# A change to a kernel

A Trainium2 kernel in Tile. Each change is traced through the code before it is run; then its result is given, and at the end why.

## The inputs

From the reference program:

~~~python
kernel_name = 'mk_adj_preln_d2_adj_256_86b661'
~~~

The reference program's inputs, by name, type and shape:

~~~text
x: float32 [3327, 256]
adj: float32 [3327, 3327]
L0_gnn_weight: float32 [256, 256]
L0_gnn_weight_u: float32 [4, 64, 1]
L0_gnn_weight_v: float32 [4, 64, 1]
L0_gnn_bias: float32 [1, 256]
L0_gnn_proj_w: float32 [256, 256]
L0_gnn_proj_b: float32 [256]
L1_gnn_W1: float32 [64, 256]
L1_gnn_W2: float32 [64, 64]
L1_gnn_W3: float32 [64, 256]
L1_gnn_U1: float32 [2, 256, 256]
L1_gnn_U2: float32 [2, 256, 256]
L1_gnn_ln_g: float32 [256]
L1_gnn_ln_b: float32 [256]
~~~

## The kernel

This version passes the check below. Parts that the changes do not touch are left out, as marked.

~~~python
from contextlib import ExitStack
import numpy as np
import concourse.bass as bass
import concourse.tile as tile
from concourse import mybir
from concourse.masks import make_identity
from concourse._compat import with_exitstack
FP = mybir.dt.float32
FR = mybir.dt.float32r
F8 = mybir.dt.float8e4
BF = mybir.dt.bfloat16
U32 = mybir.dt.uint32
# ... lines 13 to 16 left out
DRAM = bass.MemoryType.DRAM
P = 128
D = 256
DC = D // P
H = 4
O = D // H
# ... lines 23 to 25 left out
SLOPE = 0.2
# ... lines 27 to 45 left out
def kernel_body(
# ... lines 47 to 52 left out
    weight_u: bass.AP,
    weight_v: bass.AP,
    bias: bass.AP,
# ... lines 56 to 63 left out
    ln_b: bass.AP,
    out: bass.AP,
):
    nc = tc.nc
    N = x.shape[0]
# ... lines 69 to 75 stand in the diff
    small = ctx.enter_context(tc.tile_pool(name="small", bufs=3))
    dram = ctx.enter_context(tc.tile_pool(name="dram", bufs=1, space=DRAM))
    x1_d = dram.tile([N, D], FP, name="x1_d")
    z_d = dram.tile([N, D], FP, name="z_d")
    h_d = dram.tile([N, D], FP, name="h_d")
    r_d = dram.tile([N, D], FP, name="r_d")
    p_d = dram.tile([N, D], FP, name="p_d")
# ... lines 83 to 89 stand in the diff
    ident_r = const.tile([P, P], FR, name="ident_r")
    nc.vector.tensor_copy(ident_r, ident)
    mhalf = const.tile([P, 1], FP, name="mhalf")
    nc.vector.memset(mhalf, -0.5)
    one = const.tile([P, 1], FP, name="one")
    nc.vector.memset(one, 1.0)
    DX = D + 2
    wqk = const.tile([P, DC, 2 * DA], FP, name="wqk")
    def in_traced_order(begin):
        last = {}
        for ins in nc.cur_bb.bb.instructions[begin:]:
            if ins.engine not in ORDERED:
                continue
            if ins.engine in last:
                tc.add_manual_dep(
                    ins,
                    last[ins.engine].name,
# ... lines 107 to 111 left out
            last[ins.engine] = ins
    E = mybir.EngineType
    ORDERED = (E.PE, E.DVE, E.Activation, E.Pool)
    def move_rows(queue, dst, src, pn):
# ... lines 116 to 123 stand in the diff
        st = small.tile([P, 6], FP, tag="ln_st", name="ln_st")
        nc.vector.bn_stats(st[:pn], src[:pn])
        mv = small.tile([P, 2], FP, tag="ln_mv", name="ln_mv")
        nc.vector.bn_aggr(mv[:pn], st[:pn])
# ... lines 128 to 134 left out
    def hi_and_lo(qk, p, i, s):
        pn, at = rows(i), centres[:, s : s + 1]
        if i == 0:
            nc.vector.tensor_reduce(at[DA:], p[DA:, :32], AX.X, ALU.add)
            nc.vector.tensor_scalar(at[DA:], at[DA:], -1.0 / 32, None, ALU.mult)
        nc.scalar.activation(qk[:, 0, :pn], p[:, :pn], AF.Identity, bias=at)
        yield
        nc.vector.scalar_tensor_tensor(
            qk[:, 1, :pn], p[:, :pn], at, qk[:, 0, :pn].bitcast(FP), ALU.add, ALU.subtract
        )
    def queries_and_keys(xt, i, s, ptag, keys):
        pn = rows(i)
        pq = ps.tile([P, P], FP, tag=ptag, name="pq", bufs=3)
        for c in range(DC):
            nc.tensor.matmul(
                pq[:, :pn], wqk[:, c, :], xt[:, c, :pn], start=(c == 0), stop=(c == DC - 1)
            )
        yield
        t = small.tile([P, 2, P], FR, tag="qk", name="qk", bufs=1)
# ... lines 154 to 158 left out
        if keys:
            take_keys(keys, t, i)
        yield
    def new_keys(pool):
        k_sb = pool.tile([2 * DA, N + 1], FR, tag="k_sb", name="k_sb")
# ... lines 164 to 199 stand in the diff
            )
    def take_keys(keys, qk, i):
        for v in range(2):
            nc.sync.dma_start(
# ... lines 204 to 212 stand in the diff
        if part == 1:
            nc.vector.tensor_scalar(
                k_sb[:, N:], mean[:, :1], mean[:, 1:], 1.0 / N, ALU.add, ALU.mult
            )
    EARLY = NT - 2
    def load_u(pool):
        u_sb = pool.tile([P, DC, 2, D], FP, name="u_sb")
# ... lines 220 to 226 left out
    for j, v in enumerate((ROOT, -ROOT, float(np.e), -1.0, FAR, -FAR)):
# ... lines 228 to 231 left out
    right = kept.enter_context(tc.tile_pool(name="right", bufs=1, side="right"))
    pq = right
    res = right.tile([P, NT, D], FP, tag="xa", name="res")
    xf0 = new_graph(right)
    keys = new_keys(right)
    first_traced = len(nc.cur_bb.bb.instructions)
    with ExitStack() as l0:
        p0 = l0.enter_context(tc.tile_pool(name="p0", bufs=1))
        pa = l0.enter_context(tc.tile_pool(name="pa", bufs=2))
        ps = l0.enter_context(tc.tile_pool(name="ps1", bufs=1, space=PSUM))
        def bank(k, shape):
            return ps.tile(shape, FP, tag=f"b{k}", name="pt")
        if NF < NT:
            nc.gpsimd.memset(res[:, NF, :], 0.0)
        def load_x(g0, g1):
            if g0 < min(g1, NF):
                nc.sync.dma_start(
                    out=res[:, g0 : min(g1, NF), :],
                    in_=x[g0 * P : min(g1, NF) * P, :].rearrange("(t p) d -> p t d", p=P),
                )
            if NF < g1:
# ... lines 253 to 260 stand in the diff
        load_x(4, 8)
        badd = row_of(p0, bias, "badd", nc.gpsimd)
        pb = row_of(pa, proj_b, "pb", nc.gpsimd, tag="xu")
        for g0 in range(8, NT, 4):
            load_x(g0, min(g0 + 4, NT))
        w1_sb = p0.tile([P, DC, DA], FP, name="w1_sb")
        nc.scalar.dma_start(out=w1_sb, in_=w1t.rearrange("(c p) a -> p c a", p=P))
        w2_sb = p0.tile([DA, DA], FP, name="w2_sb")
        nc.scalar.dma_start(out=w2_sb, in_=w2t)
        nc.scalar.dma_start(out=wqk[:, :, DA:], in_=w3t.rearrange("(c p) a -> p c a", p=P))
        sup = p0.tile([P, NT, D], FP, name="sup")
        cf = p0.tile([P, NT, H], FP, name="cf")
        eas = p0.tile([P, NT, H], FP, name="eas")
        mv = p0.tile([P, NT, 2], FP, name="mv")
# ... lines 275 to 281 stand in the diff
                st = small.tile([P, 6], FP, tag="ln_st", name="st")
                nc.vector.bn_stats(st, res[:, i, :])
                nc.vector.bn_aggr(mv[:, i, :], st)
            g, n = nc.gpsimd, slice(g0, g1)
            g.tensor_scalar(rs[:, n], mv[:, n, 1], EPS, None, ALU.add)
            g.tensor_tensor(rs[:, n], rs[:, n], mhalf.to_broadcast([P, g1 - g0]), ALU.pow)
            g.tensor_tensor(nmr[:, n], mv[:, n, 0], rs[:, n], ALU.mult)
            g.tensor_scalar(nmr[:, n], nmr[:, n], -1.0, None, ALU.mult)
        normed, turned, made = {}, {}, {}
        def normalize(i):
            normed[i] = hn = pa.tile([P, D], FP, tag="x1", name="hn")
            nc.scalar.activation(
                hn, res[:, i, :], AF.Relu, bias=nmr[:, i : i + 1], scale=rs[:, i : i + 1]
            )
        def turn(i, k):
            hn = normed.pop(i)
            pt = bank(k, [P, 512])
            for c in range(DC):
# ... lines 300 to 306 stand in the diff
            hT, pt = turned.pop(i)
            f1, f2, pw = pt[:, D : D + H], pt[:H, D + H : D + H + P], bank(k, [P, 2, D])
            for c in range(DC):
                nc.tensor.matmul(f1, hT[:, c], wuv[:, c, 0], start=(c == 0), stop=(c == DC - 1))
            for c in range(DC):
# ... lines 312 to 340 stand in the diff
                sup[:, i].rearrange("p (h o) -> p h o", h=H),
                pw[:, 0].rearrange("p (h o) -> p h o", h=H),
                eas[:, i].unsqueeze(2).to_broadcast([P, H, O]), ALU.mult,
            )
            t = pa.tile([P, D], FP, tag="xu", name="t")
            nc.vector.tensor_add(t, pw[:, 1], res[:, i])
            nc.vector.tensor_add(res[:, i], t, badd)
        class Out:
            def __init__(r, i, ot, t0):
                r.i, r.pn, r.n0, r.ot, r.t0 = i, rows(i), i * P, ot, t0
            def divide(r, k):
                r.pt = bank(k, [P, HP + 1, P])
                for v in range(HP + 1):
                    nc.tensor.transpose(
                        r.pt[: r.pn, v, :], r.ot[:, v, r.t0 : r.t0 + r.pn], ident
                    )
            def normalize(r):
                pn, i, pt = r.pn, r.i, r.pt
                rden = small.tile([P, H], FP, tag="rden", name="rden")
                nc.vector.tensor_scalar(rden[:pn], pt[:pn, HP, ::QP], 1.0 / BIG, None, ALU.max)
                nc.vector.reciprocal(rden[:pn], rden[:pn])
                x1 = pa.tile([P, D], FP, tag="x1", name="x1")
                for h in range(H):
                    hs = slice(h * O, (h + 1) * O)
                    q0 = (h % 2) * O
                    nc.vector.scalar_tensor_tensor(
                        x1[:pn, hs], pt[:pn, h // 2, q0 : q0 + O], rden[:pn, h : h + 1],
# ... lines 368 to 373 stand in the diff
                nc.vector.bn_aggr(m[:pn, :2], st[:pn])
                g = nc.gpsimd
# ... lines 376 to 385 stand in the diff
                for c in range(DC):
# ... lines 387 to 393 stand in the diff
                pq = bank(k, [P, P])
                for c in range(DC):
                    nc.tensor.matmul(
# ... lines 397 to 403 stand in the diff
            def take_keys(r):
                for _ in r.split:
# ... lines 406 to 411 stand in the diff
                )
            def graph(r, k):
                pn, i = r.pn, r.i
                r.pu = pu = bank(k, [P, 2, D])
                for c in range(DC):
# ... lines 417 to 429 stand in the diff
                ones_of_graph(xf0, i, i + 1)
                for v in range(2):
# ... lines 432 to 440 stand in the diff
            normalize(i)
        for c in range(DC):
            for v, row in enumerate((u_row, v_row)):
                t = pa.tile([P, D], FP, tag="x1", name="wx")
                nc.vector.tensor_mul(t, wcat[:, c, 0, :], row)
                nc.vector.tensor_reduce(
                    wuv[:, c, v], t.rearrange("p (h o) -> p h o", h=H), AX.X, ALU.add
                )
        nc.vector.tensor_add(badd, badd, pb)
        turn(0, 6)
        for i in range(AHEAD):
# ... lines 452 to 459 stand in the diff
        for c in range(DC):
            nc.tensor.transpose(pt[:DA, c, :], w1_sb[:, c, :], ident)
        nc.scalar.copy(w1n, pt[:DA])
        pt = bank(2, [P, DC, DA])
        for c in range(DC):
            nc.tensor.matmul(pt[:, c, :], w1n[:, c, :], w2_sb, start=True, stop=True)
        nc.scalar.copy(wqk[:, :, :DA], pt)
        def weigh(j, at, b, cn, *heads):
# ... lines 468 to 478 stand in the diff
            for m, acc in enumerate(accs[p]):
                mn = min(512, cn - 512 * m)
                for q in range(2):
                    h = 2 * p + q
                    nc.tensor.matmul(
                        acc[q * O : (q + 1) * O, :mn], sup[:pj, j, h * O : (h + 1) * O],
                        ws[h][:pj, 512 * m : 512 * m + mn], start=(j == 0), stop=(j == NT - 1),
                    )
        def sum_weights(accs, j):
            pj = rows(j)
            for m, acc in enumerate(accs[HP]):
                mn = min(512, cn - 512 * m)
                for h in range(H):
                    nc.tensor.matmul(
                        acc[h * QP : (h + 1) * QP, :mn],
                        eas[:pj, j, h : h + 1].to_broadcast([pj, QP]),
                        ws[h][:pj, 512 * m : 512 * m + mn], start=(j == 0), stop=(j == NT - 1),
# ... lines 496 to 513 stand in the diff
                accs = [[bank(len(half) * p + m, [P, 512]) for m in half] for p in range(HP + 1)]
            at = ats.pop((b, j))
            if step + 3 < len(order):
                load_adj(*order[step + 3])
            move_rows(
                nc.gpsimd, adj_r[j * P : j * P + rows(j), c0 : c0 + cn], at[:, :cn], rows(j)
            )
            i = j + AHEAD
            weigh(j, at, b, cn, 0, 1)
            if b == 0 and AHEAD < i <= NT:
# ... lines 524 to 526 left out
            for f in on_dve.pop(step, ()):
                f()
            weigh(j, at, b, cn, 2, 3)
            if b == 0 and i + 2 < NT:
                normalize(i + 2)
            sum_features(accs, j, 0)
            if b == 0 and i < NT:
                features(i, 7)
            for f in on_pe.pop(step, ()):
                f()
            sum_features(accs, j, 1)
            if b == 0 and i + 1 < NT:
                turn(i + 1, 6)
# ... lines 540 to 548 stand in the diff
                    nc.sync.dma_start(
                        out=ug[:, :, n, :],
# ... lines 551 to 571 stand in the diff
                        (a + (4 if last else 3), lambda r=r, kb=kb: r.keys(kb)),
                        (g, lambda r=r, kc=kc: r.graph(kc)),
# ... lines 574 to 596 stand in the diff
    def load_nodes(xa, s, g):
        for t0, t1 in ((4 * g, min(4 * g + 4, NF)), (max(4 * g, NF), min(4 * g + 4, NT))):
            if t0 < t1:
                n0, n1 = t0 * P, min(t1 * P, N)
                p = min(P, n1 - n0)
                move_rows(
                    nc.sync, xa[:, t0:t1], xa_d[s][n0:n1].rearrange("(t p) d -> p t d", p=p), p
                )
    def graph(i, s, xf, ends):
        pn, n0 = rows(i), i * P
        acc = ps.tile([P, DX], FP, tag="accr", name="accr")
        dx = D if s else DX
        for g in range(NG):
            c0 = 4 * g
            a = pw.tile([P, 4, P], FR, tag="adjt", name="adjt", bufs=ADJ)
            cn = min(4, NT - c0)
            nf = min(cn, NF - c0)
            nc.sync.dma_start(
                out=a[:, :nf, :pn].bitcast(FP),
                in_=adj_r[c0 * P : (c0 + nf) * P, n0 : n0 + pn].rearrange("(c p) n -> p c n", p=P),
            )
            if nf < cn:
                move_rows(
                    nc.sync, a[:, nf, :pn].bitcast(FP), adj_r[NF * P :, n0 : n0 + pn], rows(NF)
                )
            if g == 3:
                while ends:
                    ends.pop(0)[1]()
                ad = pw.tile([P, D], FP, tag="ad", name="ad", bufs=1)
                move_rows(nc.sync, ad, (z_d if s else p_d)[n0 : n0 + pn], pn)
            todo = [(a[: rows(c0 + j), j, :pn], c0 + j) for j in range(cn)]
            if g == 0:
# ... lines 629 to 635 stand in the diff
                yield
        def add():
            if s == 0:
                nc.vector.reciprocal(rdeg[:pn, i : i + 1], acc[:pn, D : D + 1])
            nc.vector.scalar_tensor_tensor(
                ad[:pn], acc[:pn, :D], rdeg[:pn, i : i + 1], ad[:pn], ALU.mult, ALU.add
            )
            if s == STEPS - 1:
                move_rows(nc.sync, r_d[n0 : n0 + pn], ad, pn)
        def high():
            nc.scalar.copy(hl[:pn, 0], ad[:pn])
        def low():
            nc.vector.tensor_tensor(hl[:pn, 1], ad[:pn], hl[:pn, 0].bitcast(FP), ALU.subtract)
            move_rows(nc.sync, xf_d[s + 1][n0 : n0 + pn], hl.bitcast(FP), pn)
        ends.append(("dve", add))
        if s < STEPS - 1:
            hl = pw.tile([P, 2, D], FR, tag="hl", name="hl", bufs=1)
# ... lines 653 to 655 left out
    class Rows:
        def __init__(r, i, s):
            r.i, r.s, r.pn, r.n0 = i, s, rows(i), i * P
        def queries(r):
            r.q = pq.tile([2 * DA, 2, P], FR, tag="q", name="q", bufs=3)
            for d in range(2):
                nc.sync.dma_start(
                    out=r.q[d * DA : (d + 1) * DA, :, : r.pn].bitcast(FP),
                    in_=qk_d[r.s][:, :DA, r.n0 : r.n0 + r.pn].rearrange("v a n -> a v n"),
                )
            r.pg = {}
        def logits(r, k_sb, *pieces):
            pn = r.pn
            for p in pieces:
                m0 = p * 512
                mn = min(512, N + 1 - m0)
                r.pg[p] = ps.tile([P, 512], FP, tag="lg", name="pg", bufs=3)
                for v in range(2):
                    nc.tensor.matmul(
                        r.pg[p][:pn, :mn], r.q[:, v, :pn], k_sb[:, m0 : m0 + mn],
                        start=(v == 0), stop=(v == 1),
                    )
        def evict(r, copy, *pieces):
            for p in pieces:
# ... lines 680 to 682 left out
                mn = min(512, N + 1 - m0)
                copy(r.lg[: r.pn, m0 : m0 + mn], r.pg.pop(p)[: r.pn, :mn])
        def exp(r):
            pn = r.pn
            sc = small.tile([P, 13], FP, tag="sc", name="sc", bufs=4)
            nmu, r.cx, r.cu, r.c2, r.ssum, r.tgt, *r.guesses, r.step, r.per_g = (
                sc[:, j : j + 1] for j in range(13)
            )
            nc.scalar.activation(nmu[:pn], r.lg[:pn, N:], AF.Copy, scale=-1.0)
# ... lines 692 to 694 left out
            nc.scalar.activation(
                r.e[:pn], r.lg[:pn, :N], AF.Exp, bias=nmu[:pn], accum_out=r.ssum[:pn]
            )
        def guess(r):
            pn, g = r.pn, nc.gpsimd
            l2, rs, sw, a0, m = (t[:pn] for t in r.guesses)
            ssum, tgt, step, per_g = r.ssum[:pn], r.tgt[:pn], r.step[:pn], r.per_g[:pn]
            r.ends = small.tile([P, 2, 2], FP, tag="ends", name="ends", bufs=4)
            r.at = small.tile([P, 5], FP, tag="at", name="at", bufs=4)
            at = r.at[:pn, 4:]
# ... lines 705 to 712 left out
            g.tensor_tensor(at, r.cx[:pn], a0, ALU.subtract)
            g.tensor_scalar(tgt, ssum, TOP_P, None, ALU.mult)
            g.tensor_scalar(sw, rs, ssum, FAR * DENS, ALU.mult, ALU.mult)
            g.tensor_tensor(a0, r.c2[:pn], at, ALU.subtract)
# ... lines 717 to 721 left out
            g.tensor_scalar(step, a0, m, at, ALU.mult, ALU.add)
            g.tensor_tensor(r.ends[:pn, 0, :1], tgt, sw, ALU.add)
            g.tensor_tensor(r.ends[:pn, 1, :1], tgt, sw, ALU.subtract)
            for j in (0, 2):
                g.tensor_scalar(r.at[:pn, j : j + 1], ssum, TOP_P * (1 - MARGIN), None, ALU.mult)
        def aim(r, j):
            pn = r.pn
            r.ea = small.tile([P, 1], FP, tag="ea", name="ea")
            nc.scalar.activation(r.ea[:pn], r.at[:pn, 4:], AF.Exp, bias=r.c2[:pn], scale=-1.0)
            r.aims = []
            for by in (BELOW[j],) if j < PROBES - 1 else (BELOW[j], NEAR):
                aim = small.tile([P, 1], FP, tag="aim", name="aim")
                nc.scalar.activation(
                    aim[:pn], r.ea[:pn], AF.Identity, bias=r.tgt[:pn], scale=-by / half
                )
                r.aims.append(aim)
        def probe(r):
# ... lines 739 to 741 left out
            nc.scalar.activation(
                junk[:pn], r.lg[:pn, :N], AF.Exp, bias=r.at[:pn, 4:], accum_out=r.g[:pn],
                saturate=False,
            )
        def go_on(r):
            pn = r.pn
            nc.scalar.activation(r.g[:pn], r.g[:pn], AF.Copy, scale=half)
            nc.scalar.activation(
                r.at[:pn, 4:], r.g[:pn], AF.Identity, bias=r.step[:pn], scale=r.per_g[:pn]
            )
        def narrow(r, j):
            pn = r.pn
            if j == 1:
                nc.vector.tensor_scalar(
                    r.ends[:pn, :, 1], far[:pn], r.at[:pn, 4:], None, ALU.add
                )
            nc.vector.scalar_tensor_tensor(
                r.at[:pn, 1:4:2], r.g[:pn].to_broadcast([pn, 2]), half,
# ... lines 760 to 762 left out
            nc.vector.tensor_tensor(mk[:pn], r.at[:pn, 1:3], r.at[:pn, 0:2], ALU.is_ge)
            nc.vector.copy_predicated(
                r.ends[:pn],
                mk[:pn].unsqueeze(2).to_broadcast([pn, 2, 2]),
                r.at[:pn, 3:].unsqueeze(1).to_broadcast([pn, 2, 2]),
# ... lines 768 to 779 left out
            nc.vector.tensor_tensor(r.at[:pn, 4:], w, nhi, ALU.add)
        def threshold(r):
            r.th = small.tile([P, 1], FP, tag="th", name="th")
            nc.scalar.activation(
                r.th[: r.pn], r.at[: r.pn, 4:], AF.Exp, bias=r.cu[: r.pn], scale=-1.0
# ... lines 785 to 819 left out
        def make_sure(r):
            pn, g = r.pn, nc.gpsimd
            sums, top = r.found
            ok, gone, last = sure[:pn, r.s * NT + r.i], r.vm[:pn, :1], r.vm[:pn, 1:]
            g.tensor_tensor(ok[:, 1:2], r.tgt[:pn], sums[:pn, :1], ALU.subtract)
            g.tensor_tensor(ok[:, 2:], last, top[:pn], ALU.subtract)
# ... lines 826 to 854 left out
        def product(r, xa, *groups):
            for g in groups:
                if g == 0:
                    r.acc = ps.tile([P, D], FP, tag="acca", name="acca", bufs=1)
# ... lines 859 to 864 left out
        def load_sum(r):
# ... lines 866 to 868 left out
            r.x1 = pw.tile([P, D], FP, tag="y_or_x1", name="x1", bufs=1)
            move_rows(nc.sync, r.x1, x1_d[r.n0 : r.n0 + pn], pn)
        def scale(r):
# ... lines 872 to 917 left out
    def general_cut(i, s, k_sb, pows):
        r = Rows(i, s)
        pn = r.pn
# ... lines 921 to 924 left out
        for p in range(NP):
            r.logits(k_sb, p)
            m0 = p * 512
            mn = min(512, N - m0)
# ... lines 929 to 957 left out
        above, lim, ties, kept = col("above"), col("lim"), col("ties"), col("kept")
# ... lines 959 to 978 left out
    assert NP == 7 and NG == 7
# ... lines 980 to 982 left out
    PLANS = (
        (
# ... lines 985 to 988 left out
            graph b.low a.probe c.transpose.1 graph m.evict.v.6 c.transpose.4
            c.copy_transposed.s.4 d.small_products c.product.2 m.evict.v.5 m.exp a.narrow.1
            m2.logits.0 graph c.transpose.2 c.product.0 a.aim.2 c.product.6 graph graph
            b.largest m2.logits.1 c.scale c.copy_transposed.v.2 a.probe d.store_features
            m2.evict.s.0 b.last_kept m2.logits.2 c.transpose.6 c.transpose.3 graph a.narrow.2
# ... lines 994 to 996 left out
            graph c.transpose.5
# ... lines 998 to 1006 left out
            b.largest graph m2.logits.0 graph c.product.5 graph m.evict.s.6 a.aim.2 a.probe
            c.copy_transposed.s.6 c.product.6 graph m2.logits.1 m.exp a.narrow.2 b.last_kept
            m2.evict.v.0 c.scale c.features_t m2.logits.2 a.aim.3 m2.evict.s.1 graph b.make_sure
            graph c.copy_features_t c.query a.probe graph m.guess b.keep a.narrow.3
            """,
            """
            graph a.narrow.2 m3.queries b.threshold graph ends.dve c.transpose.0 a.probe graph
            a.narrow.1 m2.logits.1 c.copy_transposed.s.0 c.transpose.1 b.low graph ends.dve
# ... lines 1015 to 1019 left out
            c.copy_transposed.s.5 c.product.5 graph m.logits.6 b.last_kept m.evict.s.6
            c.copy_transposed.s.6 a.aim.2 c.product.6 a.probe b.keep graph c.scale m.evict.v.5
            a.go_on c.features_t c.copy_features_t m2.logits.0 a.probe m.evict.s.3 c.query
            d.store_features d.store_sum a.aim.3 b.make_sure graph m.logits.3
            """,
        ),
        (
            """
            c.copy_transposed.v.4 c.copy_transposed.s.0 a.probe m.logits.3 c.copy_transposed.s.3
            ends.dve m.evict.v.2 c.scale b.threshold c.load_sum m.evict.s.3 a.go_on
            c.transpose.3 m.logits.4 ends.act m.logits.5 b.low a.aim.1 a.probe c.product.6 graph
            m.logits.6 graph m.evict.s.4 graph graph a.narrow.1 m.evict.v.6 m2.logits.0
            m.evict.s.5 a.aim.2 ends.dve c.transpose.0 graph m2.logits.1 c.copy_transposed.s.1
            c.transpose.1 m3.queries c.product.1 c.transpose.6 graph c.copy_transposed.s.6
            b.largest c.store_output a.probe c.copy_transposed.v.5 m.exp b.last_kept m.guess
            a.narrow.2 b.keep a.aim.3 a.probe c.product.2 b.make_sure graph m2.logits.2
# ... lines 1036 to 1043 left out
            c.transpose.4 graph a.probe c.copy_transposed.s.3 m.evict.v.4 c.copy_transposed.v.4
            m2.logits.0 c.transpose.5 ends.dve c.transpose.6 m.exp graph c.load_sum c.product.2
            a.narrow.1 c.product.3 m2.logits.1 a.aim.2 a.probe b.largest m.guess graph
            b.last_kept c.copy_transposed.s.5 c.copy_transposed.v.6 m2.logits.2 a.narrow.2
            m2.evict.s.0 b.keep c.product.4 graph c.product.5 c.product.6 c.scale c.norm
            m2.evict.s.1 a.aim.3 graph graph a.probe a.narrow.3 graph c.store_output b.make_sure
            """,
            """
            m.evict.v.3 graph a.aim.1 b.threshold m.guess a.narrow.2 m3.queries graph
            c.transpose.0 m.logits.6 m.evict.v.6 b.low b.largest ends.dve c.transpose.1
            m.logits.4 graph c.copy_transposed.s.0 c.product.0 m.evict.s.4 c.copy_transposed.s.1
            c.transpose.2 graph c.transpose.3 c.copy_transposed.s.2 ends.act b.last_kept a.probe
            a.narrow.1 m.evict.v.5 c.copy_transposed.s.3 c.load_sum m2.logits.1 m.exp
            m2.evict.s.0 m.evict.v.2 a.narrow.3 c.product.1 c.transpose.4 c.copy_transposed.s.4
            c.transpose.5 c.product.2 c.transpose.6 m2.logits.2 a.go_on graph m.logits.3 graph
            c.product.3 c.copy_transposed.s.5 c.product.4 m2.logits.0 b.make_sure a.probe graph
            m2.evict.s.1 a.aim.2 c.product.5 b.keep c.copy_transposed.s.6 a.aim.3 c.product.6
            a.probe ends.dve c.scale a.probe c.norm c.store_output m.logits.5
# ... lines 1062 to 1074 left out
    with ExitStack() as fast:
        ps = fast.enter_context(tc.tile_pool(name="ps2", bufs=2, space=PSUM))
        px = fast.enter_context(tc.tile_pool(name="px", bufs=1))
        u_sb = load_u(px)
        pw = fast.enter_context(tc.tile_pool(name="pw", bufs=2))
        tiles = {}
# ... lines 1081 to 1085 left out
        def parts_of_graph(s, xf):
            for i in range(NT):
                yield from graph(i, s, xf, graph_ends)
        graphs, filled = parts_of_graph(0, xf0), False
        due = 0.0
        xa = res
        def filler(share):
            nonlocal due, filled
            due += share
            while due >= 1.0 - 1e-6:
                due -= 1.0
                filled = next(graphs, "all") == "all"
        def end_graph(engine):
            while graph_ends and graph_ends[0][0] == engine:
                graph_ends.pop(0)[1]()
        copies = {"v": nc.vector.tensor_copy, "s": nc.scalar.copy}
        def do(r, what, args):
            f = getattr(r, what, None)
            if what in ("logits",):
                f(keys[0], *map(int, args))
            elif what in ("evict", "copy_transposed"):
                f(copies[args[0]], *map(int, args[1:]))
# ... lines 1108 to 1113 left out
            elif what == "query":
                f(next_keys if r.i >= EARLY else None)
            elif what in ("high", "low_part"):
                next(r.qk)
            else:
                f(*map(int, args))
        for s in range(STEPS):
            end = s == STEPS - 1
            plans = [[t.split(".") for t in p.split()] for p in PLANS[s]]
            for n in range(-3, NT + 3):
                plan = plans[0 if n < 2 else 1 if n < NT else 2]
                fills = sum(t == ["graph"] for t in plan)
# ... lines 1126 to 1132 stand in the diff
                    while not filled:
                        filler(1.0)
                    while graph_ends:
                        end_graph(graph_ends[0][0])
                    graphs, filled = parts_of_graph(s + 1, load_graph(right, s + 1)), False
                    next_keys = new_keys(right)
                if n == NT + 1 and not end:
                    load_keys(next_keys, s + 1, 0)
                if n == NT + 2 and not end:
                    new_tile(s + 1, 0)
                group = 0
                for role, *what in plan:
                    if role == "graph":
# ... lines 1146 to 1152 stand in the diff
                        end_graph(what[0])
                    elif 0 <= n - ROLES[role] < NT:
                        i = n - ROLES[role]
                        if what[0] == "queries":
# ... lines 1157 to 1161 left out
            if not end:
                keys = next_keys
                new_tile(s + 1, 1)
        filler(1.0)
        assert filled and not graph_ends
        in_traced_order(first_traced)
    kept.close()
    with ExitStack() as gen:
        ps = gen.enter_context(tc.tile_pool(name="ps3", bufs=2, space=PSUM))
# ... lines 1171 to 1182 left out
        with tc.If(lost_v > 0):
            for s in range(STEPS):
                with ExitStack() as st:
                    pc = st.enter_context(tc.tile_pool(name=f"gc{s}", bufs=1))
                    pw = st.enter_context(tc.tile_pool(name=f"gw{s}", bufs=1))
                    pq = pw
                    pows = pc.tile([P, MANT], FP, name="pows")
                    for m in range(MANT):
                        nc.vector.memset(pows[:, m : m + 1], 2.0 ** -(m + 1))
# ... lines 1192 to 1198 stand in the diff
                        load_nodes(xa, s, g)
                    for i in range(NT):
                        r = general_cut(i, s, keys[0], pows)
                        ends = []
                        for _ in graph(i, s, xf, ends):
# ... lines 1204 to 1206 left out
                        for g in range(NG):
                            r.transpose(g)
                            r.copy_transposed(nc.scalar.copy, g)
                            r.product(xa, g)
                        if s == STEPS - 1:
                            r.load_sum()
                            r.scale()
                            r.norm()
                            r.store_output()
                        else:
                            r.scale()
# ... lines 1218 to 1220 left out
                            for _ in r.qk:
# ... lines 1222 to 1226 left out
def kernel(**inputs):
# ... lines 1228 to 1233 left out
    laid = {
# ... lines 1235 to 1238 left out
        "weight_u": a["L0_gnn_weight_u"].reshape(-1),
        "weight_v": a["L0_gnn_weight_v"].reshape(-1),
        "bias": a["L0_gnn_bias"].reshape(-1),
# ... lines 1242 to 1257 left out
    for i, (shape, dtype) in enumerate(_OUTS):
# ... lines 1259 to 1265 left out
~~~

## The check

Each version is built for the chip and then run in the instruction-level simulator with its race detector on. The run must end, and the outputs must be finite and agree with the reference within bounds. A version can fail by a data race, a semaphore race, a deadlock, NaN or inf, wrong values, a read of memory that it has not written, or a refusal by the build. The simulator fills memory that was never written with NaN and refuses most reads of bytes that still belong to an earlier tile. Tile gives a tile its slot at its first write; tiles of one tag take their slots in the order in which the code first writes them, while other ready work may be reordered; a deadlock over slots is found when the kernel is built. The race detector takes semaphore waits and drains, with what follows from them, as order. Queue order serves between TensorE's matmuls and transposes, except in the row-tile case below; on another engine it does not order a compute instruction's write after an earlier compute instruction's read, whatever the distance. It also counts as data races, when nothing orders them, two engines on one PSUM bank and 32-partition quadrant, reads included; two matmuls from different row tiles of one tiling mode into one bank and quadrant; and two Pool instructions in which different Q7 cores both read or both write the same 16 partitions, the cores being counted from each operand's start partition. A wait on an engine's compute instruction covers its earlier compute instructions. Most reads of SBUF or PSUM bytes last written under another tensor's name are refused, padding included.

## Change 1, to the kernel above

~~~diff
--- before.py
+++ after.py
@@ -69,7 +69,13 @@
     NT = (N + P - 1) // P
     NF = N // P
     NG = (NT + 3) // 4
-    HB = 8
+    BLOCKS = ((0, 6), (6, 14), (14, 22), (22, NT))
+    SPREADS = ((0, 4), (4, 6), (6, 10), (10, 14), (14, 18), (18, 22), (22, NT))
+    WIDE = max(t1 - t0 for t0, t1 in BLOCKS)
+    assert N == 3327 and NT == 26
+    def block_of(c):
+        b = next(b for b, (t0, t1) in enumerate(BLOCKS) if t0 <= c < t1)
+        return b, c - BLOCKS[b][0]
     def rows(i):
         return min(P, N - i * P)
     const = ctx.enter_context(tc.tile_pool(name="const", bufs=1))
@@ -83,7 +89,7 @@
     xf_d = [dram.tile([N, 2, D], FP, name=f"xf{s}_d") for s in range(STEPS)]
     xa_d = [h_d, dram.tile([N, D], FP, name="xa_d")]
     qk_d = [dram.tile([2, 2 * DA, N], FP, name=f"qk{s}_d") for s in range(STEPS)]
-    f2_d = dram.tile([H, N], FP, name="f2_d")
+    f2_d = dram.tile([H, NT * P], FP, name="f2_d")
     adj_r = dram.tile([N, N], FP, name="adj_r")
     ident = const.tile([P, P], FP, name="ident")
     make_identity(nc, ident)
@@ -116,8 +122,8 @@
         for p0, p1 in ((0, pn // 16 * 16), (pn // 16 * 16, pn)):
             if p0 < p1:
                 queue.dma_start(out=dst[p0:p1], in_=src[p0:p1])
-    def row_of(pool, src, name, queue=nc.sync, tag=None):
-        t = pool.tile([P, D], FP, tag=tag or name, name=name)
+    def row_of(pool, src, name, queue=nc.sync, tag=None, bufs=None):
+        t = pool.tile([P, D], FP, tag=tag or name, name=name, **({"bufs": bufs} if bufs else {}))
         queue.dma_start(out=t, in_=src.partition_broadcast(P))
         return t
     def mean_and_rstd(src, pn):
@@ -164,36 +170,37 @@
         return k_sb, small.tile([2 * DA, 2], FP, tag="mean", name="mean")
     def new_graph(pool):
         return [
-            pool.tile([P, min(HB, NT - c), 2 * DX - 2], FR, tag=f"xf{c}", name=f"xf{c}")
-            for c in range(0, NT, HB)
+            pool.tile([P, t1 - t0, 2 * DX - 2], FR, tag=f"xf{t0}", name=f"xf{t0}")
+            for t0, t1 in BLOCKS
         ]
     def ones_of_graph(xf, c0, c1):
-        b = c0 // HB
+        b, c = block_of(c0)
         nc.gpsimd.tensor_copy(
-            xf[b][:, c0 - b * HB : c1 - b * HB, D:DX],
+            xf[b][:, c : c + c1 - c0, D:DX],
             one.unsqueeze(2).to_broadcast([P, c1 - c0, DX - D]),
         )
     def load_graph(pool, s):
         xf = new_graph(pool)
-        for g in range(0, NT, 4):
-            b = g // HB
+        for g0, g1 in SPREADS:
             if s == 0:
-                ones_of_graph(xf, g, min(g + 4, NT))
-            for t0, t1 in ((g, min(g + 4, NF)), (max(g, NF), min(g + 4, NT))):
+                ones_of_graph(xf, g0, g1)
+            for t0, t1 in ((g0, min(g1, NF)), (max(g0, NF), g1)):
                 if t0 < t1:
+                    b, c = block_of(t0)
                     n0, n1 = t0 * P, min(t1 * P, N)
                     p = min(P, n1 - n0)
                     for v in range(2):
                         move_rows(
                             nc.gpsimd,
-                            xf[b][:, t0 - b * HB : t1 - b * HB, v * DX : v * DX + D].bitcast(FP),
+                            xf[b][:, c : c + t1 - t0, v * DX : v * DX + D].bitcast(FP),
                             xf_d[s][n0:n1, v].rearrange("(t p) d -> p t d", p=p), p,
                         )
         return xf
-    def part_of_keys(part):
-        return ((0, EARLY * P), (EARLY * P, N))[part]
+    def part_of_keys(s, part):
+        n = (EARLY if s else BLOCKS[-1][0] - 2) * P
+        return ((0, n), (n, N))[part]
     def load_keys(keys, s, part):
-        n0, n1 = part_of_keys(part)
+        n0, n1 = part_of_keys(s, part)
         for v in range(2):
             nc.sync.dma_start(
                 out=keys[0][v * DA : (v + 1) * DA, n0:n1].bitcast(FP), in_=qk_d[s][v, DA:, n0:n1]
@@ -204,9 +211,9 @@
                 out=keys[0][v * DA : (v + 1) * DA, i * P : i * P + rows(i)].bitcast(FP),
                 in_=qk[DA:, v, : rows(i)].bitcast(FP),
             )
-    def mean_of_keys(keys, part):
+    def mean_of_keys(keys, s, part):
         k_sb, mean = keys
-        n0, n1 = part_of_keys(part)
+        n0, n1 = part_of_keys(s, part)
         nc.vector.tensor_reduce(
             mean[:, part : part + 1], k_sb[:, n0:n1].bitcast(FP), AX.X, ALU.add
         )
@@ -253,8 +260,8 @@
                 move_rows(nc.sync, res[:, NF, :], x[NF * P :, :], rows(NF))
         for i in range(4):
             load_x(i, i + 1)
-        u_row = row_of(pa, weight_u, "u_row", nc.gpsimd, tag="qk")
-        v_row = row_of(pa, weight_v, "v_row", nc.gpsimd, tag="qk")
+        u_row = row_of(pa, weight_u, "u_row", nc.gpsimd, tag="qk", bufs=4)
+        v_row = row_of(pa, weight_v, "v_row", nc.gpsimd, tag="qk", bufs=4)
         wcat = p0.tile([P, DC, 2, D], FP, tag="by", name="wcat")
         nc.scalar.dma_start(out=wcat[:, :, 0, :], in_=weight.rearrange("(c p) d -> p c d", p=P))
         nc.scalar.dma_start(out=wcat[:, :, 1, :], in_=proj_wt.rearrange("(c p) d -> p c d", p=P))
@@ -275,7 +282,6 @@
         rs = p0.tile([P, NT], FP, name="rs")
         nmr = p0.tile([P, NT], FP, name="nmr")
         wuv = p0.tile([P, DC, 2, H], FP, name="wuv")
-        cb_end = p0.tile([P, H, N - (NT - 1) // HB * HB * P], FP, name="cb_end")
         def stats(g0):
             g1 = min(g0 + 2, NT)
             for i in range(g0, g1):
@@ -300,7 +306,7 @@
                 nc.tensor.transpose(
                     pt[:, c * P : (c + 1) * P], hn[:, c * P : (c + 1) * P], ident
                 )
-            hT = pa.tile([P, DC, P], FP, tag="hT", name="hT")
+            hT = pa.tile([P, DC, P], FP, tag="hT", name="hT", bufs=4)
             nc.scalar.copy(hT, pt[:, :D].rearrange("p (c n) -> p c n", c=DC))
             turned[i] = hT, pt
         def features(i, k):
@@ -312,29 +318,26 @@
                 nc.tensor.matmul(f2, wuv[:, c, 1], hT[:, c], start=(c == 0), stop=(c == DC - 1))
             for c in range(DC):
                 nc.tensor.matmul(pw, hT[:, c], wcat[:, c], start=(c == 0), stop=(c == DC - 1))
-            if i % 4 == 0:
+            t0, t1 = next(s for s in SPREADS if s[0] <= i < s[1])
+            if i == t0:
                 made["ef"] = pa.tile([H, 4, P], FP, tag="ef", name="ef", bufs=1)
             nc.scalar.activation(eas[:, i], f1, AF.Exp, scale=SLOPE)
             nc.scalar.activation(cf[:, i], f1, AF.Exp, scale=1.0 - SLOPE)
-            nc.scalar.activation(made["ef"][:, i % 4], f2, AF.Exp, scale=SLOPE - 1.0)
-            if i % 4 == 3 or i == NT - 1:
-                spread(i // 4 * 4, i + 1, made["ef"])
+            nc.scalar.activation(made["ef"][:, i - t0], f2, AF.Exp, scale=SLOPE - 1.0)
+            if i == t1 - 1:
+                spread(t0, t1, made["ef"])
             made[i] = pw
         def spread(t0, t1, ef):
-            n0, n1 = t0 * P, min(t1 * P, N)
+            n0, n1 = t0 * P, t1 * P
             nc.sync.dma_start(
                 out=f2_d[:, n0:n1], in_=ef.rearrange("h t n -> h (t n)")[:, : n1 - n0]
             )
-            b = t0 // HB
+            b, c = block_of(t0)
             for h in range(H):
-                src = f2_d[h, n0:n1]
-                if b == (NT - 1) // HB:
-                    nc.sync.dma_start(out=cb_end[:, h], in_=src.partition_broadcast(P))
-                else:
-                    nc.sync.dma_start(
-                        out=xf0[b][:, t0 - b * HB : t1 - b * HB, h * P : (h + 1) * P].bitcast(FP),
-                        in_=src.partition_broadcast(P).rearrange("q (t n) -> q t n", n=P),
-                    )
+                nc.sync.dma_start(
+                    out=xf0[b][:, c : c + t1 - t0, h * P : (h + 1) * P].bitcast(FP),
+                    in_=f2_d[h, n0:n1].partition_broadcast(P).rearrange("q (t n) -> q t n", n=P),
+                )
         def take(i):
             pw = made.pop(i)
             nc.vector.tensor_tensor(
@@ -368,6 +371,7 @@
                         res[:pn, i, hs], ALU.mult, ALU.add,
                     )
                 move_rows(nc.sync, x1_d[r.n0 : r.n0 + pn], x1, pn)
+                r.x1 = x1
                 st = small.tile([P, 6], FP, tag="ln_st", name="ln_st")
                 nc.vector.bn_stats(st[:pn], x1[:pn])
                 m = small.tile([P, 4], FP, tag="ln_m", name="ln_m")
@@ -376,10 +380,18 @@
                 g.tensor_scalar(m[:pn, 2:3], m[:pn, 1:2], EPS, None, ALU.add)
                 g.tensor_tensor(m[:pn, 2:3], m[:pn, 2:3], mhalf[:pn], ALU.pow)
                 g.tensor_scalar(m[:pn, 3:], m[:pn, :1], -1.0, m[:pn, 2:3], ALU.mult, ALU.mult)
+                r.m = m
+            def relu(r):
+                pn, i, m = r.pn, r.i, r.m
                 nc.scalar.activation(
-                    res[:pn, i], x1[:pn], AF.Relu, bias=m[:pn, 3:], scale=m[:pn, 2:3]
-                )
-                move_rows(nc.sync, h_d[r.n0 : r.n0 + pn], res[:, i], pn)
+                    res[:pn, i], r.x1[:pn], AF.Relu, bias=m[:pn, 3:], scale=m[:pn, 2:3]
+                )
+            def store(r):
+                move_rows(nc.sync, h_d[r.n0 : r.n0 + r.pn], res[:, r.i], r.pn)
+            def output(r):
+                r.normalize()
+                r.relu()
+                r.store()
             def turn(r, k):
                 pn, hn = r.pn, res[:, r.i]
                 pt = bank(k, [P, DC, P])
@@ -387,7 +399,7 @@
                     nc.tensor.transpose(
                         pt[:, c, :pn], hn[:pn, c * P : (c + 1) * P], ident[:pn, :pn]
                     )
-                r.hT = pa.tile([P, DC, P], FP, tag="hT", name="hT")
+                r.hT = pa.tile([P, DC, P], FP, tag="hT", name="hT", bufs=4)
                 nc.scalar.copy(r.hT[:, :, :pn], pt[:, :, :pn])
             def keys(r, k):
                 pn = r.pn
@@ -397,7 +409,7 @@
                         pq[:, :pn], wqk[:, c, :], r.hT[:, c, :pn],
                         start=(c == 0), stop=(c == DC - 1),
                     )
-                r.qk = pa.tile([P, 2, P], FR, tag="qk", name="qk")
+                r.qk = pa.tile([P, 2, P], FR, tag="qk", name="qk", bufs=4)
                 r.split = hi_and_lo(r.qk, pq, r.i, 0)
                 if r.i:
                     next(r.split)
@@ -406,6 +418,8 @@
                     pass
                 pn, n0 = r.pn, r.n0
                 take_keys(keys, r.qk, r.i)
+            def store_keys(r):
+                pn, n0 = r.pn, r.n0
                 nc.sync.dma_start(
                     out=qk_d[0][:, :, n0 : n0 + pn].rearrange("v a n -> a v n"),
                     in_=r.qk[:, :, :pn].bitcast(FP),
@@ -417,13 +431,15 @@
                     nc.tensor.matmul(
                         pu[:pn], r.hT[:, c, :pn], ug[:, c], start=(c == 0), stop=(c == DC - 1)
                     )
-                nc.scalar.copy(xf0[i // HB][:pn, i % HB, :D], pu[:pn, 0])
+                b, c = block_of(i)
+                nc.scalar.copy(xf0[b][:pn, c, :D], pu[:pn, 0])
                 xu = pa.tile([P, D], FP, tag="xu", name="xu")
                 nc.scalar.copy(xu[:pn], pu[:pn, 1])
                 move_rows(nc.sync, p_d[r.n0 : r.n0 + pn], xu, pn)
             def take_graph(r):
                 pn, n0, i = r.pn, r.n0, r.i
-                xc = xf0[i // HB][:, i % HB]
+                b, c = block_of(i)
+                xc = xf0[b][:, c]
                 nc.vector.tensor_tensor(
                     xc[:pn, DX:], r.pu[:pn, 0], xc[:pn, :D].bitcast(FP), ALU.subtract
                 )
@@ -432,9 +448,9 @@
                     move_rows(
                         nc.sync, xf_d[0][n0 : n0 + pn, v], xc[:, v * DX : v * DX + D].bitcast(FP), pn
                     )
-        CH = HB * P
+        CH = WIDE * P
         HP = H // 2
-        AHEAD = 10
+        AHEAD = 8
         for i in (0, 2):
             stats(i)
         for i in (0, 1):
@@ -452,8 +468,8 @@
             if i % 2 == 0:
                 stats(i + 4)
             normalize(i + 2)
-            turn(i + 1, (6, 0)[(i + 1) % 2])
-            features(i, (7, 1)[i % 2])
+            turn(i + 1, (6, 4)[(i + 1) % 2])
+            features(i, (7, 5)[i % 2])
             take(i)
         w1n = p0.tile([DA, DC, P], FP, name="w1n")
         pt = bank(2, [P, DC, P])
@@ -468,11 +484,9 @@
             pj = rows(j)
             for h in heads:
                 ws[h] = w = pa.tile([P, CH], FP, tag="w", name="w", bufs=7)
-                if cn == CH:
-                    cb = xf0[b][:pj, :, h * P : (h + 1) * P].bitcast(FP)
-                    a, o = (t[:pj].rearrange("p (t n) -> p t n", n=P) for t in (at, w))
-                else:
-                    cb, a, o = cb_end[:pj, h], at[:pj, :cn], w[:pj, :cn]
+                cw = -(-cn // P) * P
+                cb = xf0[b][:pj, :, h * P : (h + 1) * P].bitcast(FP)
+                a, o = (t[:pj, :cw].rearrange("p (t n) -> p t n", n=P) for t in (at, w))
                 nc.vector.scalar_tensor_tensor(o, cb, cf[:pj, j, h : h + 1], a, ALU.max, ALU.mult)
         def sum_features(accs, j, p):
             pj = rows(j)
@@ -496,18 +510,20 @@
                     )
         ats = {}
         def load_adj(b, j):
-            c0, pj = b * CH, rows(j)
-            cn = min(CH, N - c0)
+            c0, pj = BLOCKS[b][0] * P, rows(j)
+            cn = min(BLOCKS[b][1] * P, N) - c0
             ats[b, j] = at = pa.tile([P, CH], FP, tag="at", name="at", bufs=4)
+            if cn % P:
+                nc.gpsimd.memset(at[:, cn : -(-cn // P) * P], 0.0)
             move_rows(nc.sync, at[:, :cn], adj_t[j * P : j * P + pj, c0 : c0 + cn], pj)
-        NB = (N + CH - 1) // CH
+        NB = len(BLOCKS)
         order = [(b, j) for b in range(NB) for j in range(NT)]
         for b, j in order[:3]:
             load_adj(b, j)
         on_pe, on_dve = {}, {}
         for step, (b, j) in enumerate(order):
-            c0 = b * CH
-            cn = min(CH, N - c0)
+            c0 = BLOCKS[b][0] * P
+            cn = min(BLOCKS[b][1] * P, N) - c0
             if j == 0:
                 ws = {}
                 half = range((cn + 511) // 512)
@@ -540,9 +556,6 @@
             sum_weights(accs, j)
             if j < NT - 1:
                 continue
-            for k in sorted(on_pe):
-                for f in on_pe.pop(k):
-                    f()
             if b == 0:
                 ug = p0.tile([P, DC, 2, D], FP, tag="by", name="ug")
                 for n in range(STEPS):
@@ -551,21 +564,17 @@
                         in_=u1t[STEPS - 1 - n].rearrange("(c p) j -> p c j", p=P),
                     )
             ot = pa.tile([P, HP + 1, CH], FP, tag="ot", name="ot", bufs=1)
-            copies = (nc.scalar.copy, nc.vector.tensor_copy)
             for p in range(HP + 1):
                 for m, acc in enumerate(accs[p]):
                     mn = min(512, cn - 512 * m)
-                    copies[(p + m) % 2](ot[:, p, 512 * m : 512 * m + mn], acc[:, :mn])
-            for k in sorted(on_dve):
-                for f in on_dve.pop(k):
-                    f()
+                    nc.scalar.copy(ot[:, p, 512 * m : 512 * m + mn], acc[:, :mn])
             outs = [Out(c0 // P + t, ot, t * P) for t in range((cn + P - 1) // P)]
             if b < NB - 1:
                 last = b == NB - 2
                 for k, r in enumerate(outs):
-                    a = step + 1 + 3 * k
+                    a = step + 1 + (1 + 13 * k // 5 if last else 1 + 3 * k)
                     ka, kb, kc = ((3, 4)[k % 2], (5, 6)[k % 2], 7) if last else (6, 7, 6)
-                    g = a + 5
+                    g = a + (5 if last or k < WIDE - 1 else 4)
                     for when, f in (
                         (a, lambda r=r, ka=ka: r.divide(ka)),
                         (a + (3 if last else 2), lambda r=r, kb=kb: r.turn(kb)),
@@ -574,23 +583,36 @@
                     ):
                         on_pe.setdefault(when, []).append(f)
                     for when, f in (
-                        (a + 1, r.normalize),
-                        (a + (5 if last else 4), r.take_keys),
+                        (a + 1, r.output),
+                        (a + (5 if last else 4), lambda r=r: (r.take_keys(), r.store_keys())),
                         (g + 1, r.take_graph),
                     ):
                         on_dve.setdefault(when, []).append(f)
+        assert not on_pe
+        for k in sorted(on_dve):
+            for f in on_dve.pop(k):
+                f()
+        mean_of_keys(keys, 0, 0)
+        n = len(outs)
+        free = [3, 4, 5, 6, 7, 0, 1, 2]
         for k, r in enumerate(outs):
-            r.divide(k)
-            r.normalize()
-        mean_of_keys(keys, 0)
+            r.divide(free[k])
+        for k in range(n + 2):
+            if k < n:
+                outs[k].normalize()
+            if 0 <= k - 2:
+                outs[k - 2].keys(free[k - 2])
+            if k < n:
+                outs[k].relu()
+            if 0 <= k - 2:
+                outs[k - 2].take_keys()
+            if 0 <= k - 1 < n:
+                outs[k - 1].turn(free[n + k - 1])
         for k, r in enumerate(outs):
-            r.turn(2 + k)
-        for k, r in enumerate(outs):
-            r.keys(4 + k)
-            r.take_keys()
-        for k, r in enumerate(outs):
-            r.graph(k)
+            r.graph(free[n + k])
             r.take_graph()
+            r.store_keys()
+            r.store()
     pl = ctx.enter_context(tc.tile_pool(name="pl", bufs=1))
     lng = row_of(pl, ln_g, "lng")
     lnb = row_of(pl, ln_b, "lnb")
@@ -629,7 +651,8 @@
                 todo.insert(0, (ident_r[:pn, :pn], i))
             for n, (w, c) in enumerate(todo):
                 begin, end = g == 0 and n == 0, g == NG - 1 and n == len(todo) - 1
-                xc = xf[c // HB][: rows(c), c % HB]
+                b, at = block_of(c)
+                xc = xf[b][: rows(c), at]
                 nc.tensor.matmul(acc[:pn, :dx], w, xc[:, :dx], start=begin, stop=False)
                 nc.tensor.matmul(acc[:pn, :D], w, xc[:, DX:], start=False, stop=end)
             if g < NG - 1:
@@ -1126,7 +1149,7 @@
                 if s and n == -3:
                     continue
                 if n == -1:
-                    mean_of_keys(keys, 1)
+                    mean_of_keys(keys, s, 1)
                     if s:
                         xa = right.tile([P, NT, D], FP, tag="xa", name="xa")
                 if n == NT and not end:
@@ -1146,7 +1169,7 @@
                         if s and n == 0 and group < NG:
                             load_nodes(xa, s, group)
                         if n == NT + 1 and not end and group == 1:
-                            mean_of_keys(next_keys, 0)
+                            mean_of_keys(next_keys, s + 1, 0)
                         group += 1
                         filler(parts(s, n) / fills)
                     elif role == "ends":
@@ -1192,7 +1215,7 @@
                     keys, u_sb = new_keys(pc), load_u(pc)
                     for part in (0, 1):
                         load_keys(keys, s, part)
-                        mean_of_keys(keys, part)
+                        mean_of_keys(keys, s, part)
                     xf = load_graph(pc, s)
                     xa = pc.tile([P, NT, D], FP, name="xa")
                     for g in range(NG):
~~~

### Trace

1. The hunks in order:
 - `HB` gives way to `BLOCKS`, `SPREADS`, `WIDE`=8 and `block_of`.
 - `f2_d` becomes [4, 3328].
 - `row_of` takes `bufs`.
 - `new_graph`, `ones_of_graph` and `load_graph` index by block; `part_of_keys`, `load_keys` and `mean_of_keys` take the step.
 - Tags "qk" and "hT" of `pa` get 4 slots; `cb_end` goes.
 - `features` and `spread` follow `SPREADS`.
 - `Out.normalize` splits into `normalize`, `relu`, `store`; `store_keys` is split off.
 - `AHEAD` goes from 10 to 8, with early banks (6,4) and (7,5).
 - `weigh` always reads `xf0[b]`; `load_adj` memsets a pad column.
 - The flush of `on_pe` and `on_dve` at each block's end goes, `ot` is evicted by ScalarE only, and the schedule and tail are rewritten.
 - `graph` and the general path use `block_of` and the new signature.

2. Geometry. N=3327 gives NT=26, NF=25, rows(25)=127, as the assert says. Block widths are 6, 8, 8, 4 tiles, so `cn` is 768, 1024, 1024, 3327-2816=511. Accumulators: `half` has 2, 2, 2, 1 members, so banks 0..5 in the first three blocks and 0..2 in the last. In block 0, m=1 has mn=256, and both the matmuls and the eviction use :256.

3. Is the column-weight source complete? Spreads (0,4) and (4,6) fire at i=3 and i=5, inside `range(AHEAD)`=0..7, before step 0 reads all 6 tiles of `xf0[0]`. Spreads (6,10), (10,14), (14,18), (18,22), (22,26) fire at i=9 to 25, i.e. j=1 to 17 of block 0. Block 1 begins at step 26. No spread crosses a block. A two-tile spread reads `[: n1 - n0]`=256 columns of `ef`, exactly the two tiles written. `ef` has one slot, whose reader is the DMA traced earlier, so no cycle.

4. Node 3327 does not exist; what stands in its column? `res[:, NF]` is memset to 0 and then 127 rows are loaded; stats, rsqrt with EPS and relu stay finite, and `features` computes all 128 columns of f2. So `f2_d[:, 3327]` is written, and n1=26*128=3328 fits the new width.

5. Block 3 weights: `cw`=512, `at[:, 511:512]` is memset to 0.0 since 511 % 128 = 127, and the DMA fills :511. `cb` is [pj,4,128], `a` and `o` are [pj,4,128]. The matmul reads `w` up to 511. The memset and the DMA touch disjoint bytes of a recycled "at" slot: could the DMA overtake the old readers? Tile makes every write of the tile obey the slot's release, not just the first. Could the Pool memset block? It needs the `at` of step s-1, whose readers (`weigh` on VectorE, the `adj_r` store) are traced earlier, so Pool order closes no cycle.

6. Early banks. `turn(i+1)` alternates 6, 4 and `features(i)` 7, 5. The last early users are turn(7,4), read by features(7,5), and `take(7)`; turn(8,6) is consumed by features(8,7) at j=0. `accs` take b4 and b5 at step 0, with all earlier users traced before. `w1n` uses b2 twice and is copied out each time. At step j the sum needs `sup[:, j]`, made by `take(j)`; the early loop gives 0..7 and the left-out lines hold the later takes, running ahead by 7.

7. Schedule without the flush; S is a block's last step and the next block has S+1..S+26. Block 0's outs: k=5, a=S+17, graph S+22. Block 1's outs: k=7, a=S+1+22=S+23, turn S+25, keys S+26, `take_keys` S+27, graph at g=a+4=S+27, `take_graph` S+28. The last three spill into block 3. Is anything they need gone? `ot` (one slot) is read only by `divide`, at S+23, before block 2's eviction. Block 3's accumulators are b0..b2, while the spill uses b6 and b7. Its `xf0[1]` region was last weighed in block 1.
 In-block banks: divide b6 at a, read at a+1; graph b6 at a+5, read at a+6 before the divide of k+2 in the same step, since `on_dve` runs first. Turn b7 at a+2, keys b7 at a+3, read at a+4, next turn at a+5.

8. Block 2's outs in block 3: offsets 1+13k//5 are 1,3,6,8,11,14,16,19. For k=7, a=S+20, turn 23, keys 24, graph 25, `take_graph` 26. All `on_pe` entries are at most S+26, so `assert not on_pe` holds. Banks 3/4, 5/6 and 7 are clear of 0..2; b7 is refilled at least 2 steps apart and read one step later. The first bank 6 turn is at S+7, after the spill.

9. Tail, n=4. Divides take b3..b6. Then: k=0 normalize0, relu0; k=1 normalize1, relu1, turn0 in b7; k=2 normalize2, keys0 in b3, relu2, take_keys0, turn1 in b0; k=4 keys2 in b5, turn3 in b2; k=5 keys3 in b6. Each keys bank held a divide already read by its normalize; graph reuses 7,0,1,2 after the hT copies. b0..b2 were evicted. `hT` is held for 4 outs until graph: 4 slots. `qk` is held for 4 outs until `store_keys`: 4 slots. x1 is made and last used within one trip: 2 slots. No slot cycle.
 `r.m` and `r.x1` are set in `normalize` before `relu`. `next(r.split)` and then the loop in `take_keys` exhaust the generator once.

10. Keys: step 0 splits at (22-2)*128=2560. `mean_of_keys(keys, 0, 0)` comes after the `on_dve` flush, so tiles 0..19 are taken; part 1 at n=-1 sums 2560..3327. Together they cover N. Step 1 keeps EARLY=24 in load and mean alike. The general path gives both parts the same s.

11. `load_graph`: (22,26) splits into (22,25) and (25,26), the latter c=3, p=127. Row width is 514, so h*P up to 512 and v*DX+D=514 fit. `graph` reads `[: rows(c)]` only; `Out.graph`, `ones_of_graph` and `take_graph` wrote those under the same tile. Queries read `qk_d[0]` and the general path `h_d`; both are stored earlier in trace order, and DRAM tiles are tracked.

12. Space: "hT" and "qk" add 2 slots of 1024 B each, 4096 B. `cb_end` frees 4*255*4=4080, padded to 4096. `xf` before: 3*16448+4128=53472 B; after: 12352+2*16448+8224=53472 B. Growth is zero.

13. Engine legality: the pad memset is Pool on SBUF; ScalarE reads PSUM, which the Trainium skill's PSUM page allows; no new Pool operand lies in PSUM. ScalarE evictions against matmuls in one bank get Tile's same-bank ordering.

14. Nothing found fails. The riskiest access is the spilled graph of block 1's last tile in b6 during block 3, closed by the accumulators of that block using only b0..b2 and by the first turn in b6 coming at S+7. The forecast is that the version passes; some doubt remains over the left-out lines at the loop's takes and stats.

Verdict before the run: it passes the check (chance of passing: 80 in 100).

### Result

The version passed the check. It also gave the right result on a Trainium2 chip.

## Why change 1 passed

A near version deadlocked:

~~~text
DeadlockException: Deadlock detected!
Tile q_5115 (needed by I-5116, InstDMACopy from kernel.py::686) is waiting for a slot of tag 'q' (without tag= or offset=, a tile's tag is its name) of pool 'right' (bufs=3); all of that tag's slots are held by q_4829, q_4844, q_4932.
Tile hT_4723 (needed by I-4724, InstTensorCopy from kernel.py::404) is waiting for a slot of tag 'hT' (without tag= or offset=, a tile's tag is its name) of pool 'pa' (bufs=2); all of that tag's slots are held by hT_4665, hT_4694.
If the tiles on a line above must be live at the same time, raise bufs= for their tag or give some of them another tag.
  line 1285, in kernel: with _tile.TileContext(nc) as tc:
~~~

From that version to this one (the hunks that bear on the fault; 5 others are left out):

~~~diff
--- before.py
+++ after.py
@@ -307,5 +307,5 @@
                     pt[:, c * P : (c + 1) * P], hn[:, c * P : (c + 1) * P], ident
                 )
-            hT = pa.tile([P, DC, P], FP, tag="hT", name="hT")
+            hT = pa.tile([P, DC, P], FP, tag="hT", name="hT", bufs=4)
             nc.scalar.copy(hT, pt[:, :D].rearrange("p (c n) -> p c n", c=DC))
             turned[i] = hT, pt
@@ -401,5 +400,5 @@
                         pt[:, c, :pn], hn[:pn, c * P : (c + 1) * P], ident[:pn, :pn]
                     )
-                r.hT = pa.tile([P, DC, P], FP, tag="hT", name="hT")
+                r.hT = pa.tile([P, DC, P], FP, tag="hT", name="hT", bufs=4)
                 nc.scalar.copy(r.hT[:, :, :pn], pt[:, :, :pn])
             def keys(r, k):
~~~

The easiest place to break is the tail, where `turn` for outs 0 to 3 is traced before any `graph`. Each `r.hT` is read first by `keys` and last by the matmuls of `r.graph(free[n + k])`, in a loop after every turn. All four tiles are therefore live at once, and `tag="hT", name="hT", bufs=4` gives them four slots.

The near version left the tag at the two slots of `pa`. Its message shows `hT_4723` waiting while `hT_4665` and `hT_4694` hold both. These are likely the tiles of outs 2, 0 and 1. The copy of out 2 needs `graph` of out 0 to free a slot. `in_traced_order` chains PE instructions in traced order, so that graph stands behind `keys` of out 2, which reads the very tile that waits. That closes the cycle.

The `q` line is likely a consequence: the holders' reads are PE matmuls of the next phase, behind the same chain.

The rule comes from the message and code: a slot is freed only after its tile's last use, here a read. In the passing kernel before the change, every turn also preceded every graph, but the last block had two tiles (3327 - 3072 = 255 columns), so two slots sufficed. `BLOCKS` makes it four. Nothing of the near version reached a chip; this version was right on one.

The trace in hindsight. The forecast was right. Step 9 decided it: it counted that "`hT` is held for 4 outs until graph: 4 slots", which is the line whose absence deadlocked the near version. It did not name the PE chain of `in_traced_order` that makes two slots fatal. Step 12's sum, 12352 + 32896 + 8224 = 53472, recounts correctly. Step 6 rested on left-out lines for the later `take` calls, as step 14 admitted; the passing run and the chip result settle that doubt.

To carry over. When a change lengthens a tail loop or splits its stages, count per tag how many tiles are live between first write and last reader, and where engine order is pinned, compare that count with `bufs`.
